# Ordering of the scalar engine's exponentials and shift presets on the score bank in the attention phase

A Trainium2 kernel in raw Bass, reviewed for correctness before it was run.

## The reference

~~~python
import numpy as np
import jax
import jax.numpy as jnp
def _softmax(x, axis=-1):
    return jax.nn.softmax(x, axis=axis)
def _gelu(x):
    return jax.nn.gelu(x, approximate=True)
def _silu(x):
    return jax.nn.silu(x)
def _sigmoid(x):
    return jax.nn.sigmoid(x)
def _layernorm(x, axis=-1, eps=1e-05):
    m = jnp.mean(x, axis=axis, keepdims=True)
    v = jnp.var(x, axis=axis, keepdims=True)
    return (x - m) / jnp.sqrt(v + eps)
def _scatter_add(tgt, idx, src, axis=0):
    return tgt.at[idx].add(src)
def _segment_sum(src, seg, n):
    return jax.ops.segment_sum(src, seg, n)
kernel_name = 'mk_flamingo_gated_d1_seqx_r4_3ae2ac'
def setup_inputs(seed: int=0):
    np.random.seed(seed)
    _w = jnp.asarray
    def _rec_inputs():
        import jax
        import jax.numpy as jnp
        _rk = jax.random.key(seed)
        x = -0.0002928 + 1 * jax.random.normal(jax.random.fold_in(_rk, 1), (8, 512, 256), jnp.float32)
        _lenS = 512 - jax.random.randint(jax.random.fold_in(_rk, 7), (8,), 0, max(1, 512 // 4) + 1, jnp.int32)
        _lenS2 = 512 - jax.random.randint(jax.random.fold_in(_rk, 8), (8,), 0, max(1, 512 // 4) + 1, jnp.int32)
        _ctx_1024P = jax.random.normal(jax.random.fold_in(_rk, 11), (8, 16, 256), jnp.float32)
        _ctx_1024c = jax.random.dirichlet(jax.random.fold_in(_rk, 511), 0.3 * jnp.ones((16,), jnp.float32), (8, 512))
        _ctx_1024t = jnp.einsum('bsk,bkd->bsd', _ctx_1024c, _ctx_1024P)
        _ctx_1024t = _ctx_1024t * jax.lax.rsqrt(jnp.mean(jnp.square(_ctx_1024t)) + 1e-12) * 0.953939
        ctx_1024 = -1.39393e-06 + 0.999914 * (_ctx_1024t + 0.3 * jax.random.normal(jax.random.fold_in(_rk, 611), (8, 512, 256), jnp.float32))
        _g = jax.random.normal(jax.random.fold_in(_rk, 9001), (2, 1), jnp.float32)
        _g = jnp.sign(_g) * jnp.maximum(jnp.abs(_g), 1.0) + (_g == 0) * 1.0
        g_xattn = _g[0]
        g_ffn = _g[1]
        return (x, ctx_1024, g_xattn, g_ffn)
    x, ctx_1024, g_xattn, g_ffn = _rec_inputs()
    def _L0_xattn_setup():
        import jax, jax.numpy as jnp
        import numpy as np
        B, S, D, H = (2, 512, 256, 16)
        DK = D // H
        key = jax.random.key(seed)
        ks = jax.random.split(key, 11)
        s = 1.0 / np.sqrt(D)
        w = lambda k: jax.random.normal(k, (D, D), jnp.float32) * s
        b = lambda k: jax.random.normal(k, (D,), jnp.float32) * s
        return {'query': jax.random.normal(ks[0], (B, S, D), jnp.float32), 'key': jax.random.normal(ks[1], (B, S, D), jnp.float32), 'value': jax.random.normal(ks[2], (B, S, D), jnp.float32), 'Wq': w(ks[3]), 'bq': b(ks[4]), 'Wk': w(ks[5]), 'bk': b(ks[6]), 'Wv': w(ks[7]), 'bv': b(ks[8]), 'Wo': w(ks[9]), 'bo': b(ks[10])}
    _L0_xattn_all = _L0_xattn_setup()
    _L0_xattn_in = {k: v for k, v in _L0_xattn_all.items() if k in ('Wq', 'bq', 'Wk', 'bk', 'Wv', 'bv', 'Wo', 'bo')}
    del _L0_xattn_all
    def _L0_ffn_setup():
        import jax, jax.numpy as jnp
        import numpy as np
        QMAX = 127.0
        def _ste_round(v):
            return v + jax.lax.stop_gradient(jnp.round(v) - v)
        def _act_fake_quant(x, clip_factor):
            scale = jax.nn.sigmoid(clip_factor) * jnp.max(jnp.abs(x)) / QMAX
            return jnp.clip(_ste_round(x / scale), -QMAX - 1.0, QMAX) * scale
        def _weight_fake_quant(w):
            scale = jnp.max(jnp.abs(w), axis=1, keepdims=True) / QMAX
            return jnp.clip(_ste_round(w / scale), -QMAX - 1.0, QMAX) * scale
        key = jax.random.key(seed)
        k1, k2, k3, k4 = jax.random.split(key, 4)
        B, S, H, I = (8, 2048, 256, 704)
        return {'x': jax.random.normal(k1, (B, S, H), dtype=jnp.float32), 'clip_x': jnp.full((1,), 4.0, dtype=jnp.float32), 'clip_down': jnp.full((1,), 4.0, dtype=jnp.float32), 'w_gate': jax.random.normal(k2, (I, H), dtype=jnp.float32) * 0.02, 'w_up': jax.random.normal(k3, (I, H), dtype=jnp.float32) * 0.02, 'w_down': jax.random.normal(k4, (H, I), dtype=jnp.float32) * 0.02}
    _L0_ffn_all = _L0_ffn_setup()
    _L0_ffn_in = {k: v for k, v in _L0_ffn_all.items() if k in ('clip_x', 'clip_down', 'w_gate', 'w_up', 'w_down')}
    del _L0_ffn_all
    return {'x': x, 'ctx_1024': ctx_1024, 'g_xattn': g_xattn, 'g_ffn': g_ffn, 'L0_xattn_Wq': _L0_xattn_in['Wq'], 'L0_xattn_bq': _L0_xattn_in['bq'], 'L0_xattn_Wk': _L0_xattn_in['Wk'], 'L0_xattn_bk': _L0_xattn_in['bk'], 'L0_xattn_Wv': _L0_xattn_in['Wv'], 'L0_xattn_bv': _L0_xattn_in['bv'], 'L0_xattn_Wo': _L0_xattn_in['Wo'], 'L0_xattn_bo': _L0_xattn_in['bo'], 'L0_ffn_clip_x': _L0_ffn_in['clip_x'], 'L0_ffn_clip_down': _L0_ffn_in['clip_down'], 'L0_ffn_w_gate': _L0_ffn_in['w_gate'], 'L0_ffn_w_up': _L0_ffn_in['w_up'], 'L0_ffn_w_down': _L0_ffn_in['w_down']}
def reference(x, ctx_1024, g_xattn, g_ffn, L0_xattn_Wq, L0_xattn_bq, L0_xattn_Wk, L0_xattn_bk, L0_xattn_Wv, L0_xattn_bv, L0_xattn_Wo, L0_xattn_bo, L0_ffn_clip_x, L0_ffn_clip_down, L0_ffn_w_gate, L0_ffn_w_up, L0_ffn_w_down):
    import jax
    import jax.numpy as jnp
    def _L0_xattn_ref(query, key, value, Wq, bq, Wk, bk, Wv, bv, Wo, bo):
        import jax, jax.numpy as jnp
        import numpy as np
        B, S, D, H = (2, 512, 256, 16)
        DK = D // H
        Bq, Sq, _ = query.shape
        Sk = key.shape[1]
        q = (query @ Wq + bq).reshape(Bq, Sq, H, DK)
        k = (key @ Wk + bk).reshape(Bq, Sk, H, DK)
        v = (value @ Wv + bv).reshape(Bq, Sk, H, DK)
        scores = jnp.einsum('bqhd,bkhd->hbqk', q, k) / np.sqrt(DK)
        attn = jax.nn.softmax(scores.reshape(H * Bq, Sq, Sk), axis=0).reshape(H, Bq, Sq, Sk)
        out = jnp.einsum('hbqk,bkhd->bqhd', attn, v).reshape(Bq, Sq, H * DK)
        return out @ Wo + bo
    def _L0_ffn_ref(x, clip_x, clip_down, w_gate, w_up, w_down):
        import jax, jax.numpy as jnp
        import numpy as np
        QMAX = 127.0
        def _ste_round(v):
            return v + jax.lax.stop_gradient(jnp.round(v) - v)
        def _act_fake_quant(x, clip_factor):
            scale = jax.nn.sigmoid(clip_factor) * jnp.max(jnp.abs(x)) / QMAX
            return jnp.clip(_ste_round(x / scale), -QMAX - 1.0, QMAX) * scale
        def _weight_fake_quant(w):
            scale = jnp.max(jnp.abs(w), axis=1, keepdims=True) / QMAX
            return jnp.clip(_ste_round(w / scale), -QMAX - 1.0, QMAX) * scale
        xq = _act_fake_quant(x, clip_x[0])
        gate = jnp.einsum('bsh,ih->bsi', xq, _weight_fake_quant(w_gate))
        up = jnp.einsum('bsh,ih->bsi', xq, _weight_fake_quant(w_up))
        h = _act_fake_quant(jax.nn.silu(gate) * up, clip_down[0])
        return jnp.einsum('bsi,hi->bsh', h, _weight_fake_quant(w_down))
    x = x + jnp.tanh(g_xattn[0]) * _L0_xattn_ref(_layernorm(x, axis=-1), ctx_1024, ctx_1024, L0_xattn_Wq, L0_xattn_bq, L0_xattn_Wk, L0_xattn_bk, L0_xattn_Wv, L0_xattn_bv, L0_xattn_Wo, L0_xattn_bo)
    x = x + jnp.tanh(g_ffn[0]) * _L0_ffn_ref(_layernorm(x, axis=-1), L0_ffn_clip_x, L0_ffn_clip_down, L0_ffn_w_gate, L0_ffn_w_up, L0_ffn_w_down)
    return x
_drawn_inputs = setup_inputs
def setup_inputs(seed=0):
    import zlib
    import numpy as np
    out = dict(_drawn_inputs(seed))
    spreads = {}
    factors = {'L0_ffn_w_gate': 4.686, 'L0_ffn_w_up': 4.669, 'L0_ffn_w_down': 4.595}
    for name, (base, spread) in spreads.items():
        noise = np.random.default_rng([zlib.crc32(name.encode()), seed]).standard_normal(out[name].shape)
        drawn = base * np.exp(spread * noise) if base else spread * noise
        out[name] = jnp.asarray(drawn.astype(out[name].dtype))
    for name, factor in factors.items():
        out[name] = (out[name] * factor).astype(out[name].dtype)
    return out
~~~

## The kernel before

This version passed the check below.

Parts that the change does not touch are left out, as marked.

~~~python
from contextlib import ExitStack
import concourse.bass as bass
from concourse import mybir
F32 = mybir.dt.float32
BF16 = mybir.dt.bfloat16
ALU = mybir.AluOpType
ACT = mybir.ActivationFunctionType
AX = mybir.AxisListType
RMAX = bass.bass_isa.ReduceOp.max
P = 128
B, S, D, H = 8, 512, 256, 16
DK = D // H
NC = S // P
DC = D // P
CT = B * P
BANK = 512
I = 704
IC = (I + P - 1) // P
IL = I - (IC - 1) * P
EPS = 1e-5
QMAX = 127.0
MAGIC = 12582912.0
LOWEST = -3.0e38
K_PARTS = (0, 0, 1, 1, 0, 2, 1, 2)
Q_PARTS = (0, 1, 0, 1, 2, 0, 2, 1)
# ... lines 26 to 39 left out
KRING = 4
NT = NC * B
TB = 4
def prepare(nc, sem, x, ctx_in, wq, bq, wk, bk, wv, bv, wg, wu, wd, k_stack, q_stack, keep):
# ... lines 44 to 46 left out
    UB, GB = 3, 3
    with ExitStack() as es:
        def sb(name, shape, dt=F32):
            return es.enter_context(nc.sbuf_tensor(name, shape, dt))
# ... lines 51 to 80 left out
        psT = es.enter_context(nc.psum_tensor("psT", [P, 2, BANK], F32))
        psP = es.enter_context(nc.psum_tensor("psP", [P, 4, BANK], F32))
        psV = es.enter_context(nc.psum_tensor("psV", [P, 2, BANK], F32))
# ... lines 84 to 91 left out
        TR = 2 * DC * 2
        UN = 8
        units = [(m, dc, n) for m in range(2) for dc in range(DC) for n in range(2)]
        START = ((4,), (5,), (6,), (7, 8), (9, 10), (11, 12), (13, 14), (15,))
# ... lines 96 to 403 left out
def maxima(nc, sem, k_stack, q_stack, keep):
    shift = keep["shift"]
    LANES = 2
    GROUPS = B // LANES
    UNITS = GROUPS * NC
    RING = 2
    COPIED = NC - 1
    with ExitStack() as es:
        k_head = es.enter_context(nc.sbuf_tensor("k_head", [P, 2, NC, CT], BF16))
        q_head = es.enter_context(nc.sbuf_tensor("q_head", [P, 2, NC, CT], BF16))
        copies = es.enter_context(nc.sbuf_tensor("copies", [P, RING, COPIED, LANES * S], BF16))
        high = es.enter_context(nc.sbuf_tensor("high", [P, NC, LANES * S], BF16))
        ps = es.enter_context(nc.psum_tensor("ps_max", [P, NC, LANES * S], F32))
# ... lines 417 to 447 left out
                                pe.wait_ge(copied, g * COPIED + (kc + 1 - COPIED))
                        for j in range(LANES):
                            b = bp * LANES + j
                            last = nc.tensor.matmul(
                                ps[:, kc, j * S:(j + 1) * S], k_head[:, i, kc, b * P:(b + 1) * P],
                                q_head[:, i].rearrange("p c (b q) -> p c b q", q=P)[:, :, b, :], start=True, stop=True)
                        last.then_inc(scored, 1)
                head(0, 0, True)
                head(0, 1, False)
                with pe.Fori(1, H // 2) as r:
                    head(r, 0, False)
                    head(r, 1, False)
            @block.scalar
            def _(act):
                def head(r, i, first):
                    for bp in range(GROUPS):
                        g = (r * 2 + i) * GROUPS + bp
                        if not (first and bp < RING):
                            act.wait_ge(updated, (g - RING) * 2 + 2)
                        for kc in range(COPIED):
                            act.wait_ge(scored, g * NC + (kc + 1))
                            nc.scalar.activation(copies[:, bp % RING, kc, :], ps[:, kc, :], ACT.Copy).then_inc(copied, 1)
                head(0, 0, True)
                head(0, 1, False)
                with act.Fori(1, H // 2) as r:
                    head(r, 0, False)
                    head(r, 1, False)
            @block.vector
            def _(dve):
                nc.vector.memset(high[:], LOWEST).then_inc(high_set, 1)
                dve.wait_ge(high_set, 1)
                def head(r, i, first):
                    for bp in range(GROUPS):
                        g = (r * 2 + i) * GROUPS + bp
                        if not (first and bp == 0):
                            dve.wait_ge(updated, g * 2 - 1)
                        dve.wait_ge(scored, g * NC + NC)
                        nc.vector.tensor_tensor(high[:, COPIED, :], ps[:, COPIED, :], high[:, COPIED, :], ALU.max
                                                ).then_inc(updated, 1)
                        if not (first and bp == 0):
                            dve.wait_ge(updated, g * 2)
                        dve.wait_ge(copied, g * COPIED + COPIED)
                        nc.vector.tensor_tensor(high[:, 0:COPIED, :], copies[:, bp % RING], high[:, 0:COPIED, :], ALU.max
                                                ).then_inc(updated, 1)
                head(0, 0, True)
                head(0, 1, False)
                with dve.Fori(1, H // 2) as r:
                    head(r, 0, False)
                    head(r, 1, False)
                dve.wait_ge(updated, 2 * GROUPS * H)
                nc.vector.tensor_tensor(shift[:], high[:, :, 0:S], high[:, :, S:2 * S], ALU.max).then_inc(folded, 1)
def store_sums(sp, rows_out, out_s, stored):
    for b in range(B):
        rows = slice(32 * (b % (B // 2)), 32 * (b % (B // 2) + 1))
        sp.dma_start(rows_out[:, :, b, :].rearrange("a (r p) q -> p (a r) q", p=32),
                     out_s[rows, :].rearrange("p (r b q) -> p r b q", b=2, q=P)[:, :, b // (B // 2), :]).then_inc(stored, 16)
def attend(nc, sem, k_stack, q_stack, out_parts, ffn_small, x_first, keep):
    vpad, shift, ks, qs, out_s = keep["vpad"], keep["shift"], keep["ks"], keep["qs"], keep["out_s"]
    k_loaded, q_loaded, stored = keep["k_loaded"], keep["q_loaded"], keep["stored"]
    HB = B // 2
    STEPS = NC * H
    ALL = NC * STEPS
    LAG = 20
    SLAG = 17
    RING = 21
    def slot(i):
        i %= STEPS
        return RING if i == STEPS - 1 else i % RING
    def preset(i):
        return i % 2 == 1
    def presets(i):
        return (i + 1) // 2
    def pool_share(i, ending):
        if ending and i >= STEPS - H:
            return 3 if i < STEPS - H // 2 else 2
        return 5 + i % 2
    def shift_at(shift, qc, kc):
        return shift[:, kc, bass.ds(qc * P, P)].rearrange("p (a q) -> p a q", a=1)
    with ExitStack() as es:
        def sb(name, shape, dt=F32):
            return es.enter_context(nc.sbuf_tensor(name, shape, dt))
        e = sb("e", [P, RING + 1, CT])
        summed = sb("summed", [P, P])
        recip = sb("recip", [P, 2, P])
        minus = sb("minus", [P, P], BF16)
        zero_w = sb("zero_w", [P, P], BF16)
        ps = [es.enter_context(nc.psum_tensor(f"ps_att{i}", [P, BANK], F32)) for i in range(2)]
        total = es.enter_context(nc.psum_tensor("total", [P, BANK], F32))
        recip_v = es.enter_context(nc.psum_tensor("recip_v", [P, BANK], F32))
        acc = es.enter_context(nc.psum_tensor("acc", [P, 4 * BANK], F32))
        (minus_set, zeros_set, scored, exped, sum_done, recip_ready, recip_copied, pool_scaled, dve_scaled, multiplied,
         gathered, shift_set) = (sem(n) for n in ("minus_set", "zeros_set", "scored", "exped", "sum_done", "recip_ready",
                                       "recip_copied", "pool_scaled", "dve_scaled", "multiplied", "gathered", "shift_set"))
        with nc.Block() as block:
            @block.sync
            def _(sp):
                def chunk(qc, first, last):
                    for i in range(STEPS):
                        if i == LAG + 2 and not first:
                            store(qc - 1)
                        if last and i + KRING >= STEPS:
                            continue
                        sp.wait_ge(scored, qc * (2 * STEPS) + (2 * i + 2))
                        nxt = (i + KRING) % STEPS
                        sp.dma_start(ks[:, nxt % KRING, :], k_stack[nxt // H, nxt % H]
                                     ).then_inc(k_loaded[nxt % KRING], 16)
                        if not last and i >= STEPS - H:
                            h = i % H
                            sp.dma_start(qs[:, h, :], q_stack[bass.ds(qc + 1, 1), h].rearrange("a p x -> (a p) x")
                                         ).then_inc(q_loaded[h], 16)
                def store(qc):
                    sp.wait_ge(gathered, qc + 1)
                    store_sums(sp, out_parts[bass.ds(qc, 1)], out_s, stored)
                chunk(0, True, False)
                with sp.Fori(1, NC - 1) as qc:
                    chunk(qc, False, False)
                chunk(NC - 1, False, True)
                wo, bo, *scalars = ffn_small
                sp.dma_start(keep["wo_s"][:], wo.rearrange("(c p) n -> p c n", p=P)).then_inc(keep["small_loaded"], 16)
                sp.dma_start(keep["bo_s"][:], bcast_rows(bo, D)).then_inc(keep["small_loaded"], 16)
                for j, g in enumerate(scalars):
                    sp.dma_start(keep["gates"][:, j:j + 1], bcast_rows(g, 1)).then_inc(keep["small_loaded"], 16)
                sp.wait_ge(scored, 2 * ALL)
                sp.dma_start(keep["x_first"], x_first).then_inc(keep["x_loaded"][0], 16)
                for c in range(NC - 1):
                    sp.wait_ge(stored, 16 * B * (c + 1))
                    sp.dma_start(keep["oT"][:, c], out_parts[c].rearrange("(m p) b q -> p m (b q)", p=P)
                                 ).then_inc(keep["o_loaded"][c], 16)
            @block.tensor
            def _(pe):
                def scores(qc, i, half, waited):
                    kc, h = i // H, i % H
                    if half == 0:
                        pe.wait_ge(k_loaded[i % KRING], (qc * (STEPS // KRING) + (i // KRING + 1)) * 16)
                        if kc == 0:
                            pe.wait_ge(q_loaded[h], (qc + 1) * 16)
                    if waited:
                        pe.wait_ge(exped, qc * (2 * STEPS) + (2 * i + half - 1))
                    if half == 0 and preset(i):
                        pe.wait_ge(shift_set, qc * (STEPS // 2) + presets(i))
                    else:
                        nc.tensor.matmul(ps[half][:], minus[:], shift_at(shift, qc, kc).to_broadcast([P, HB, P]),
                                         start=True, stop=False, skip_group_check=True)
                    for j in range(HB):
                        b = half * HB + j
                        last = nc.tensor.matmul(ps[half][:, j * P:(j + 1) * P], ks[:, i % KRING, b * P:(b + 1) * P],
                                                qs[:, h, b * P:(b + 1) * P], start=False, stop=j == HB - 1,
                                                skip_group_check=True)
                    last.then_inc(scored, 1)
                def times_v(done, i, half):
                    kc, h = i // H, i % H
                    if half == 0:
                        pe.wait_ge(pool_scaled, done)
                        pe.wait_ge(dve_scaled, done)
                    for b in range(half * HB, (half + 1) * HB):
                        col = ((h // 2) * 2 + b // HB) * P
                        grp = 32 * (b % HB)
                        v_col = (h // 2) * 3 * DK + DK * (h % 2)
                        last = nc.tensor.matmul(acc[grp:grp + 32, col:col + P], vpad[:, kc, b, v_col:v_col + 32],
                                                e[:, slot(i), b * P:(b + 1) * P], start=False, stop=False,
                                                skip_group_check=True)
                    if half:
                        last.then_inc(multiplied, 1)
                def clear():
                    for j in range(4):
                        nc.tensor.matmul(acc[:, j * BANK:(j + 1) * BANK], zero_w[:],
                                         zero_w[:, 0:1].to_broadcast([P, BANK]), start=True, stop=False,
                                         skip_group_check=True)
                pe.wait_ge(minus_set, 2)
                pe.wait_ge(zeros_set, 1)
                def chunk(qc, first):
                    for i in range(STEPS):
                        for half in range(2):
                            scores(qc, i, half, not (first and i == 0))
                            if i == LAG and half == 0:
                                if not first:
                                    pe.wait_ge(gathered, qc)
                                clear()
                            if i >= LAG or not first:
                                times_v(qc * STEPS + (i - LAG + 1), (i - LAG) % STEPS, half)
                chunk(0, True)
                with pe.Fori(1, NC) as qc:
                    chunk(qc, False)
                for i in range(STEPS - LAG, STEPS):
                    for half in range(2):
                        times_v((NC - 1) * STEPS + i + 1, i, half)
            @block.scalar
            def _(act):
                def gather(done):
                    act.wait_ge(multiplied, done)
                    nc.scalar.activation(out_s[:], acc[:], ACT.Copy).then_inc(gathered, 1)
                def chunk(qc, first):
                    for i in range(STEPS):
                        if not (first and i < RING):
                            act.wait_ge(multiplied, qc * STEPS + (i - RING + 1))
                        for half in range(2):
                            act.wait_ge(scored, qc * (2 * STEPS) + (2 * i + half + 1))
                            nc.scalar.activation(e[:, slot(i), half * BANK:(half + 1) * BANK], ps[half][:], ACT.Exp,
                                                 scale=DK ** -0.5).then_inc(exped, 1)
                            if half == 0 and i + 1 < STEPS and preset(i + 1):
                                act.wait_ge(exped, qc * (2 * STEPS) + (2 * i + 1))
                                nc.scalar.activation(ps[0][:].rearrange("p (b q) -> p b q", q=P),
                                                     shift_at(shift, qc, (i + 1) // H).to_broadcast([P, HB, P]), ACT.Copy,
                                                     scale=-1.0).then_inc(shift_set, 1)
                        if i == LAG - 1 and not first:
                            gather(qc * STEPS)
                chunk(0, True)
                with act.Fori(1, NC) as qc:
                    chunk(qc, False)
                act.wait_ge(stored, (NC - 1) * 16 * B)
                gather(ALL)
            @block.gpsimd
            def _(pool):
                add_identity(pool, minus[:], -1.0, minus_set)
                pool.memset(zero_w[:], 0.0).then_inc(zeros_set, 1)
                def chunk(qc, ending):
                    for i in range(STEPS):
                        kc = i // H
                        if i % H == 0:
                            pool.wait_ge(recip_ready, qc * NC + (kc + 1))
                        share = pool_share(i, ending)
                        part = e[:, slot(i), 0:share * P].rearrange("p (b q) -> p b q", q=P)
                        nc.gpsimd.tensor_tensor(part, part, recip[:, kc % 2, :].rearrange("p (a q) -> p a q", a=1)
                                                .to_broadcast([P, share, P]), ALU.mult).then_inc(pool_scaled, 1)
                with pool.Fori(0, NC - 1) as qc:
                    chunk(qc, False)
                chunk(NC - 1, True)
            @block.vector
            def _(dve):
                def scale(i, ending=False):
                    kc = (i // H) % NC
                    share = pool_share(i % STEPS, ending)
                    part = e[:, slot(i), share * P:CT].rearrange("p (b q) -> p b q", q=P)
                    nc.vector.tensor_tensor(part, part, recip_v[:, (kc % 2) * P:(kc % 2 + 1) * P]
                                            .rearrange("p (a q) -> p a q", a=1).to_broadcast([P, B - share, P]),
                                            ALU.mult).then_inc(dve_scaled, 1)
                SUMS = 2 * H + 1
                def chunk(qc, first):
                    for i in range(STEPS):
                        kc, h = i // H, i % H
                        done = qc * (NC * SUMS) + kc * SUMS
                        dve.wait_ge(exped, qc * (2 * STEPS) + (2 * i + 1))
                        if h:
                            dve.wait_ge(sum_done, done + 2 * h)
                            nc.vector.tensor_tensor(total[:], total[:], e[:, slot(i), 0:BANK], ALU.add).then_inc(sum_done, 1)
                        else:
                            nc.vector.tensor_copy(total[:], e[:, slot(i), 0:BANK]).then_inc(sum_done, 1)
                        if i >= SLAG or not first:
                            if h == SLAG % H:
                                dve.wait_ge(recip_copied, qc * NC + (i - SLAG + STEPS) // H - NC + 1)
                            scale(i - SLAG)
                        dve.wait_ge(exped, qc * (2 * STEPS) + (2 * i + 2))
                        dve.wait_ge(sum_done, done + (2 * h + 1))
                        nc.vector.tensor_tensor(total[:], total[:], e[:, slot(i), BANK:CT], ALU.add).then_inc(sum_done, 1)
                        if h == H - 1:
                            dve.wait_ge(sum_done, done + (SUMS - 1))
                            nc.vector.tensor_reduce(summed[:], total[:].rearrange("p (b q) -> p q b", q=P), AX.X,
                                                    ALU.add).then_inc(sum_done, 1)
                            dve.wait_ge(sum_done, done + SUMS)
                            if not (first and kc < 2):
                                dve.wait_ge(pool_scaled, qc * STEPS + (i + 1 - 2 * H))
                            nc.vector.reciprocal(recip[:, kc % 2, :], summed[:]).then_inc(recip_ready, 1)
                            dve.wait_ge(recip_ready, qc * NC + (kc + 1))
                            nc.vector.tensor_copy(recip_v[:, (kc % 2) * P:(kc % 2 + 1) * P], recip[:, kc % 2, :]
                                                  ).then_inc(recip_copied, 1)
                chunk(0, True)
                with dve.Fori(1, NC) as qc:
                    chunk(qc, False)
                for i in range(STEPS - SLAG, STEPS):
                    if i % H == 0:
                        dve.wait_ge(recip_copied, NC * NC)
                    scale(i, ending=True)
def ffn(nc, sem, x, out_parts, out, keep):
    wT, wd_T, w_scale, wd_row = keep["wT"], keep["wd_T"], keep["w_scale"], keep["wd_row"]
    wo_s, bo_s, gates, oT, hs = keep["wo_s"], keep["bo_s"], keep["gates"], keep["oT"], keep["hs"]
    x_v = x.rearrange("b (c p) d -> c p b d", p=P)
    o_v = out.rearrange("b (c p) d -> c p b d", p=P)
    NB = NT // TB
    PAIRS = B // 2
    with ExitStack() as es:
        def sb(name, shape, dt=F32):
            return es.enter_context(nc.sbuf_tensor(name, shape, dt))
        ident_b = sb("ident_b4", [P, P], BF16)
        minus_exp = sb("minus_exp", [P, 2])
        tanh_g = sb("tanh_g", [P, 2])
        clip = sb("clip", [P, 2])
        x2 = sb("x2", [P, NT, D])
        xn = sb("xn", [P, NT, D])
        xmax = sb("xmax", [P, NB])
        amax = sb("amax", [P, 4])
        x_scale = sb("x_scale", [P, 3])
        h_scale = sb("h_scale", [P, 3])
        hmax = sb("hmax", [P, NB * IC // 2])
        gscale = sb("gscale", [P, 2 * IC])
        row = sb("row", [P, D])
        s = {n: sem("f_" + n) for n in (
            "id_b", "pad_set", "exp_ready", "tanh_ready", "bias_ready", "x_biased", "y_ready", "x2_ready", "shift_ready",
            "xn_ready", "var_ready", "root_ready", "xmax_ready", "xmax_all", "rounded", "xq_ready", "xq_turned",
            "xqT_ready", "gu_ready", "sil_ready", "u_ready", "h_dve", "h_pool", "hmax_ready", "hmax_all", "h_rounded",
            "h_whole", "hq_ready", "hq_act", "down_ready", "down_used", "sum_ready", "last_summed", "chain1", "chain2")}
        x_loaded = keep["x_loaded"]
        written = sem("f_written")
        with ExitStack() as e1:
            def sb1(name, shape, dt=F32):
                return e1.enter_context(nc.sbuf_tensor(name, shape, dt))
            bo_g = sb1("bo_g", [P, D])
            stats = sb1("stats4", [P, NT, 6])
            mv = sb1("mv4", [P, NT, 2])
            ve = sb1("ve4", [P, NT])
            root = sb1("root4", [P, NT])
            rstd = sb1("rstd4", [P, NT])
            tmp = sb1("tmp4", [P, NT])
            nbias = sb1("nbias", [P, NT])
            spare = sb1("spare", [P, 1])
            psY = e1.enter_context(nc.psum_tensor("psY", [P, 8, BANK], F32))
            with nc.Block() as block:
                @block.sync
                def _(sp):
                    for c in range(NC):
                        if c:
                            sp.dma_start(x2[:, c * B:(c + 1) * B, :], x_v[c]).then_inc(x_loaded[c], 16)
                        else:
                            store_sums(sp, out_parts[NC - 1:NC], keep["out_s"], keep["stored"])
                        if c == 1:
                            sp.wait_ge(keep["stored"], 16 * B * NC)
                            sp.dma_start(oT[:, NC - 1], out_parts[NC - 1].rearrange("(m p) b q -> p m (b q)", p=P)
                                         ).then_inc(keep["o_loaded"][NC - 1], 16)
                @block.gpsimd
                def _(pool):
                    pool.wait_ge(s["bias_ready"], 1)
                    for c in range(NC):
                        pool.wait_ge(x_loaded[c], 16)
                        for half in range(2):
                            t = slice(c * B + half * TB, c * B + (half + 1) * TB)
                            src = x2[:, t, :] if c else keep["x_first"][:, t, :]
                            nc.gpsimd.tensor_tensor(x2[:, t, :], src, bo_g[:].rearrange("p (a n) -> p a n", a=1)
                                                    .to_broadcast([P, TB, D]), ALU.add).then_inc(s["x_biased"], 1)
                    pool.wait_ge(s["x_biased"], 2 * NC)
                    add_identity(pool, ident_b[:], 1.0, s["id_b"])
                    pool.wait_ge(s["xmax_ready"], 1)
                    nc.gpsimd.partition_all_reduce(amax[:, 1:2], amax[:, 0:1], P, RMAX).then_inc(s["xmax_all"], 1)
                @block.tensor
                def _(pe):
                    pe.wait_ge(keep["small_loaded"], 16 * 6)
                    for n in range(NT // 2):
                        c, b2 = n // PAIRS, n % PAIRS
                        if b2 == 0:
                            pe.wait_ge(keep["o_loaded"][c], 16)
                        if n >= 8:
                            pe.wait_ge(s["x2_ready"], n - 7)
                        for j in range(2):
                            b = 2 * b2 + j
                            for m in range(DC):
                                last = nc.tensor.matmul(psY[:, n % 8, j * D:(j + 1) * D], oT[:, c, m, b * P:(b + 1) * P],
                                                        wo_s[:, m, :], start=m == 0, stop=m == DC - 1)
                        last.then_inc(s["y_ready"], 1)
                @block.scalar
                def _(act):
                    act.wait_ge(keep["small_loaded"], 16 * 6)
                    nc.scalar.activation(tanh_g[:], gates[:, 0:2], ACT.Tanh).then_inc(s["tanh_ready"], 1)
                    nc.scalar.activation(minus_exp[:], gates[:, 2:4], ACT.Exp, scale=-1.0).then_inc(s["exp_ready"], 1)
                    act.wait_ge(s["tanh_ready"], 1)
                    def root_of(c):
                        act.wait_ge(s["var_ready"], c + 1)
                        t = slice(c * B, (c + 1) * B)
                        nc.scalar.activation(root[:, t], ve[:, t], ACT.Sqrt).then_inc(s["root_ready"], 1)
                    for c in range(NC):
                        act.wait_ge(s["var_ready"], c + 1)
                        t = slice(c * B, (c + 1) * B)
                        nc.scalar.activation(root[:, t], ve[:, t], ACT.Sqrt).then_inc(s["root_ready"], 1)
                        act.wait_ge(s["shift_ready"], c + 1)
                        for k in range(c * B, (c + 1) * B if c < NC - 1 else c * B + TB):
                            ins = nc.scalar.activation(xn[:, k, :], x2[:, k, :], ACT.Identity, scale=rstd[:, k:k + 1],
                                                       bias=nbias[:, k:k + 1])
                            if k % TB == TB - 1:
                                ins.then_inc(s["xn_ready"], 1)
                    nc.scalar.activation(spare[:], tanh_g[:, 0:1], ACT.Silu)
                @block.vector
                def _(dve):
                    step = Chain(dve, s["chain1"])
                    dve.wait_ge(keep["small_loaded"], 16 * 6)
                    dve.wait_ge(s["tanh_ready"], 1)
                    nc.vector.tensor_scalar(bo_g[:], bo_s[:], tanh_g[:, 0:1], None, ALU.mult).then_inc(s["bias_ready"], 1)
                    def residual(n):
                        t = slice(2 * n, 2 * n + 2)
                        dve.wait_ge(s["y_ready"], n + 1)
                        dve.wait_ge(s["x_biased"], n // 2 + 1)
                        nc.vector.scalar_tensor_tensor(
                            out=x2[:, t, :], in0=psY[:, n % 8, :].rearrange("p (a n) -> p a n", a=2),
                            scalar=tanh_g[:, 0:1], in1=x2[:, t, :], op0=ALU.mult, op1=ALU.add).then_inc(s["x2_ready"], 1)
                    def statistics(n):
                        dve.wait_ge(s["x2_ready"], n + 1)
                        for t in (2 * n, 2 * n + 1):
                            ins = nc.vector.bn_stats(stats[:, t, :], x2[:, t, :])
                        step(ins)
                    def variance(c):
                        for t in range(c * B, (c + 1) * B):
                            ins = nc.vector.bn_aggr(mv[:, t, :], stats[:, t, :])
                        step(ins)
                        t = slice(c * B, (c + 1) * B)
                        nc.vector.tensor_scalar(ve[:, t], mv[:, t, 1], EPS, None, ALU.add).then_inc(s["var_ready"], 1)
# ... lines 849 to 892 left out
        GB, UB, SB = 2, 4, 5
        POOL_J = (2, 4)
        DVE_J = tuple(j for j in range(IC) if j not in POOL_J)
        with ExitStack() as e2:
            xq = e2.enter_context(nc.sbuf_tensor("xq", [P, 2, TB, D], BF16))
            xqT = e2.enter_context(nc.sbuf_tensor("xqT", [P, 2, DC, BANK], BF16))
            sil = e2.enter_context(nc.sbuf_tensor("sil", [P, SB, BANK], F32))
            up = e2.enter_context(nc.sbuf_tensor("up", [P, 2, BANK], F32))
            psX = e2.enter_context(nc.psum_tensor("psX", [P, 2, 2 * BANK], BF16))
            psG = e2.enter_context(nc.psum_tensor("psG", [P, GB, BANK], F32))
            psU = e2.enter_context(nc.psum_tensor("psU", [P, UB, BANK], F32))
# ... lines 904 to 1037 left out
        with ExitStack() as e3:
            hq = e3.enter_context(nc.sbuf_tensor("hq", [P, 2, IC, BANK], BF16))
            DVE_H = 5
            psD = e3.enter_context(nc.psum_tensor("psD", [P, 4, 2 * BANK], F32))
# ... lines 1042 to 1114 left out
def flamingo_block(nc, x, ctx_in, g_x, g_f, wq, bq, wk, bk, wv, bv, wo, bo, clip_x, clip_d, wg, wu, wd, out):
    k_stack = nc.dram_tensor("k_stack", [NC, H, P, CT], BF16, kind="Internal").ap()
    q_stack = nc.dram_tensor("q_stack", [NC, H, P, CT], BF16, kind="Internal").ap()
    out_parts = nc.dram_tensor("out_parts", [NC, D, B, P], F32, kind="Internal").ap()
    with ExitStack() as ctx:
        def sem(name):
            return ctx.enter_context(nc.semaphore(name))
        def sb(name, shape, dt):
            return ctx.enter_context(nc.sbuf_tensor(name, shape, dt))
        V_LEN = (H // 2) * 3 * DK
# ... lines 1125 to 1157 left out
        with ExitStack() as att:
            keep["shift"] = att.enter_context(nc.sbuf_tensor("shift", [P, NC, S], BF16))
# ... lines 1160 to 1164 left out
_INS = ["x", "ctx_1024", "g_xattn", "g_ffn", "L0_xattn_Wq", "L0_xattn_bq", "L0_xattn_Wk", "L0_xattn_bk",
        "L0_xattn_Wv", "L0_xattn_bv", "L0_xattn_Wo", "L0_xattn_bo", "L0_ffn_clip_x", "L0_ffn_clip_down",
        "L0_ffn_w_gate", "L0_ffn_w_up", "L0_ffn_w_down"]
def kernel(**inputs):
# ... lines 1169 to 1174 left out
    for name in _INS:
        a = _np.ascontiguousarray(inputs[name])
        arrays[f"in_{name}_dram"] = a
        args.append(nc.dram_tensor(f"in_{name}_dram", a.shape, _mybir.dt.from_np(a.dtype), kind="ExternalInput").ap())
    out = nc.dram_tensor("out_dram", (B, S, D), F32, kind="ExternalOutput").ap()
# ... lines 1180 to 1183 left out
~~~

## The change

In the attention phase, every odd step has the scalar engine put the negated shift into `ps[0]`, so the tensor engine can accumulate scores on it without the extra `minus` matmul. The change makes the scalar engine issue that preset directly after the exponential that empties the bank, without first waiting on its own `exped` count. This is meant to remove a pipeline drain from half of the steps on a busy engine. The engine's program order is relied on to keep the exponential's read ahead of the preset's write.

~~~diff
--- before.py
+++ after.py
@@ -644,9 +644,8 @@
                             act.wait_ge(scored, qc * (2 * STEPS) + (2 * i + half + 1))
                             nc.scalar.activation(e[:, slot(i), half * BANK:(half + 1) * BANK], ps[half][:], ACT.Exp,
                                                  scale=DK ** -0.5).then_inc(exped, 1)
                             if half == 0 and i + 1 < STEPS and preset(i + 1):
-                                act.wait_ge(exped, qc * (2 * STEPS) + (2 * i + 1))
                                 nc.scalar.activation(ps[0][:].rearrange("p (b q) -> p b q", q=P),
                                                      shift_at(shift, qc, (i + 1) // H).to_broadcast([P, HB, P]), ACT.Copy,
                                                      scale=-1.0).then_inc(shift_set, 1)
                         if i == LAG - 1 and not first:
~~~

## The check

The check is the build for the chip, then a run in the instruction-level simulator with its race detector on. The run must end, and the outputs must be finite and agree with the reference within bounds. The ways it can end:

A. it passes
B. a data race: two accesses to the same memory (SBUF, PSUM or DRAM) that nothing orders, a PSUM bank conflict among them
C. a semaphore race: a wait that different increments can meet, or an increment or clear that is not ordered with a wait and can change what the wait sees
D. deadlock or hang: instructions wait on each other for ever, whether the build finds the cycle, the simulator stops, or the run times out
E. NaN or inf turns up in an output or on the way
F. wrong values: finite, but they differ from the reference by more than the check allows
G. a read of memory that was never written or still holds another tile's data, or an access out of bounds
H. the build refuses the kernel: no space, an operand or instruction that the hardware rules do not allow, or a check of the builder such as low-precision accumulation
I. the chip stops the program with an error

## The review, before the run

**`ps[0]`, exponential against preset (least trusted).** For even `i` and `half == 0`, ACT issues `nc.scalar.activation(e[:, slot(i), ...], ps[half][:], ACT.Exp, ...).then_inc(exped, 1)`, which reads all 512 columns of `ps[0]`. The next ACT instruction is now the `ACT.Copy` with `scale=-1.0`, which writes the same 512 columns.

The removed wait had the value `qc * 128 + 2 * i + 1`, which is exactly that exponential's own increment. At `qc = 0, i = 0` it waited for `exped >= 1`. At `i = 2` it waited for 5.

No other wait lies between the two instructions. The `scored` wait for `2 * i + 1` comes before the exponential, and the one for `2 * i + 2` comes after the preset. The write-after-read is therefore ordered only by position in ACT's queue.

**Does queue order suffice?** ACT is a strict FIFO, and both instructions walk the bank in the same order. The Trainium skill page "ScalarE: Activation LUTs" reports that back-to-back ACTIVATEs overlap by about 93 ns, so the second may start before the first has finished. Wrong values look unlikely, because the exponential's reads run ahead of the copy's writes. A detector that wants a completion for each conflicting pair would still report it.

**What the rest of the kernel does.**
- In `maxima`, DVE waits on its own `updated` before touching `high` again.
- In `attend`, DVE waits on `sum_done` and `recip_ready`. The wait for `done + SUMS` also covers the later overwrite of `total`.
- The reuse of `recip` and `recip_v` is covered by `recip_copied` and the `exped` chain.
- No visible same-engine write-after-read outside PE is left without a wait. Most of those waits are also needed for read-after-write, so they do not settle whether a pure write-after-read is exempt. The removed line was the one visible wait with only that purpose.

**Tensor engine against preset: safe.** For odd `i`, `scores` waits for `exped >= 2 * i - 1`, the previous half-0 exponential, and then for `shift_set >= qc * 32 + (i + 1) // 2`. Presets happen after even `i = 0..62`, 32 per chunk, which matches `STEPS // 2`. The previous step's matmuls on `ps[0]` finished before the exponential, by `scored`.

**Accumulation bits: safe.** Even steps open `ps[0]` with the full-width `minus` matmul and `start=True`, so the bits are set. The odd step's `start=False` matmuls add to ACT's data as before.

**Semaphore counts: unchanged.** Removing a wait changes no increment. `exped` still rises by 128 per chunk and `shift_set` by 32, both from ACT alone, so no wait gains a second source. A wait fewer cannot create a deadlock.

**`e` ring: safe.** ACT still waits for `multiplied >= qc * 64 + i - 20` before it writes slot `i`. The preset does not touch `e`.

**`shift`: safe.** It is written in `maxima` and only read here.

**`ps[1]` and other banks: safe.** The preset touches `ps[0]` only. PE's half-1 scores of the same step use the separate tensor `ps[1]`.

**Shapes, memory and numerics: unchanged.** The preset's operands, dtype, scale and broadcast are as in the passing version. No buffer is added and nothing is read unwritten.

The decision rests on whether the detector lets an in-order engine overwrite what its preceding instruction reads. A tightly tuned loop that paid for this wait on every odd step suggests it was required, though the in-order argument for a pass has real weight.

Chances: A 34, B 60, C 1, D 1, E 0, F 2, G 1, H 1, I 0.
Forecast: B.

## The result

The version failed with a data race.

~~~text
RaceCondition: Single-core race (core 0)
WRITE(ps_att0) without proper synchronization with prior op READ(ps_att0) which is Activation instruction #330, but this WRITE is only synchronized with Activation instructions through #329.
Prior Instruction I-6498 : ACT Activation wait:S[scored]>=1 out=[dt.float32@e_set:[[22528, 128], [1, 512]]] in=[dt.float32@ps_att0_set:[[512, 128], [1, 512]], 0, 0.25, 0] func=ActivationFunctionType.Exp  update:S[exped]++1
Current Instruction I-6499 : ACT Activation out=[dt.float32@ps_att0_set:[[512, 128], [1, 512]]] in=[dt.bfloat16@shift_set:[[2048, 128], [0, 4], [1, 128]], 0, -1, 0] func=ActivationFunctionType.Copy  update:S[shift_set]++1
~~~

## The repair

A later version passed the same check. Against the failing version:

~~~diff
--- before.py
+++ after.py
@@ -639,18 +639,20 @@
                 def chunk(qc, first):
                     for i in range(STEPS):
                         if not (first and i < RING):
                             act.wait_ge(multiplied, qc * STEPS + (i - RING + 1))
                         for half in range(2):
                             act.wait_ge(scored, qc * (2 * STEPS) + (2 * i + half + 1))
                             nc.scalar.activation(e[:, slot(i), half * BANK:(half + 1) * BANK], ps[half][:], ACT.Exp,
                                                  scale=DK ** -0.5).then_inc(exped, 1)
                             if half == 0 and i + 1 < STEPS and preset(i + 1):
+                                act.wait_ge(exped, qc * (2 * STEPS) + (2 * i + 1))
+                                act.wait_ge(zeros_set, 1)
                                 nc.scalar.activation(ps[0][:].rearrange("p (b q) -> p b q", q=P),
                                                      shift_at(shift, qc, (i + 1) // H).to_broadcast([P, HB, P]), ACT.Copy,
                                                      scale=-1.0).then_inc(shift_set, 1)
                         if i == LAG - 1 and not first:
                             gather(qc * STEPS)
                 chunk(0, True)
                 with act.Fori(1, NC) as qc:
                     chunk(qc, False)
                 act.wait_ge(stored, (NC - 1) * 16 * B)
~~~

## Why

**The fault.** In ACT's `chunk`, the exponential of half 0 reads the whole of `ps[0]`. When the next step is odd, the `ACT.Copy` with `scale=-1.0` then writes the whole of `ps[0]`.

The deleted line, `act.wait_ge(exped, qc * (2 * STEPS) + (2 * i + 1))`, stood between them. Its value counts exactly up to that exponential's own `.then_inc(exped, 1)`. Without it, nothing between the two waits for the read to complete.

**The message, counted out.** The prior instruction carries `wait:S[scored]>=1`. ACT's wait value is `qc * 128 + 2 * i + half + 1`, so 1 is met only by `qc = 0`, `i = 0`, `half = 0`. That is the first exponential of `chunk(0, True)`.

`preset(1)` is true, so the preset for step 1 follows at once. It is I-6499 after I-6498, and its printed form has no wait at all. Both operands are 128 partitions by 512 columns of `ps_att0`, so the overlap is total.

The detector therefore knows only that Activation instructions through #329 are complete, while the reader is #330. The write lacks exactly one completion, which the deleted wait used to supply with the value `exped >= 1`. The same pair arises after every even `i` in each chunk; only the first is reported.

The `scored` wait before the exponential orders PE's matmuls ahead of the read. It says nothing of the read itself. The next `scored` wait, for half 1, comes after the preset.

**The repair.** It puts the deleted `exped` line back unchanged. Each preset then starts only after the exponential that reads the bank has completed. This is a real ordering between read and write, so it removes the race as well as the report.

The other new line, `act.wait_ge(zeros_set, 1)`, has nothing to do with it. `zeros_set` is raised once, by GpSimd's `pool.memset(zero_w[:], 0.0)`, and ACT never touches `zero_w`. PE passes `pe.wait_ge(zeros_set, 1)` before its first score matmul. ACT has already waited for `scored` when it reaches the preset, so the value is there by then.

The runs agree: the kernel before the change had the `exped` line without the `zeros_set` wait and passed. No run of the `zeros_set` wait without the `exped` line is shown; by the counting above it would not order the pair.

**Not settled.** The simulator stopped at the race, so nothing shows whether the failing version's values would have been right. Which lines give the ordering through #329 is not fixed by the message either.

## On a chip

Harm on a chip is not shown either way. The Trainium skill page "ScalarE: Activation LUTs" says back-to-back ACTIVATEs overlap by about 93 ns, so the preset may start before the exponential has finished. By the code both walk the same columns in the same order, which would keep each write behind its read if the pipeline stays in order, but no page measures this write-after-read on ScalarE.

## The review in hindsight

The review was right, in both place and letter. The deciding step was its search for any other wait between the two instructions: the `scored` wait for `2 * i + 1` stands before the exponential and the one for `2 * i + 2` after the preset. It concluded that "The write-after-read is therefore ordered only by position in ACT's queue." Working out that the removed value was "exactly that exponential's own increment" showed what the line had been for.

It also kept two questions apart: whether values would go wrong, which it thought unlikely, and whether a detector wants a completion for each conflicting pair. The message confirms the second for this pair and leaves the first open.

The weakest support was that "A tightly tuned loop that paid for this wait on every odd step suggests it was required". That is an inference from habit, and the kernel gives no rule for a pure write-after-read on one engine. The 34 left for a pass reflects that gap.

## What to carry to other kernels

When a same-engine wait is deleted, find the instruction whose increment met it, and check whether a later instruction overwrites what that one read or wrote, or reads what it wrote. If no other wait between the two covers that completion, this race detector can report the pair: here it did so for a write directly after a read on the in-order scalar engine. Judge each line of a repair by which completion it adds: a wait whose value an earlier wait on the same engine already guarantees, as with `zeros_set` here, orders nothing new.
